# A change to a kernel

A Trainium2 kernel in raw Bass. Each change is traced through the code before it is run; then its result is given, and at the end why.

## The inputs

From the reference program:

~~~python
kernel_name = 'mk_xattn_ffn_d1_seqx_r4_cf60b7'
~~~

The reference program's inputs, by name, type and shape:

~~~text
x: float32 [16, 112, 256]
ctx_1024: float32 [16, 375, 256]
L0_xattn_Wq: float32 [256, 256]
L0_xattn_bq: float32 [256]
L0_xattn_Wk: float32 [256, 256]
L0_xattn_bk: float32 [256]
L0_xattn_Wv: float32 [256, 256]
L0_xattn_bv: float32 [256]
L0_ffn_weight: float32 [256, 256]
L0_ffn_gamma: float32 [256]
L0_ffn_beta: float32 [256]
~~~

## The kernel

This version passes the check below. Lines that stand in the diff are not repeated here, as marked.

~~~python
from contextlib import ExitStack
# ... lines 2 to 8 stand in the diff
P = 128
# ... lines 10 to 16 stand in the diff
    KD = D // P
    KT = 3
    TP = SK // KT
    assert SK == KT * TP and TP <= P and D == KD * P and SQ <= P
    ROWS = B * SQ
    W2 = KD * D
    PAIRS = B // 2
    ctx_rows = ctx.rearrange("b (p j) d -> b p (j d)", j=KT)
    with ExitStack() as stack:
        def sb(name, shape, dt=F32):
            return stack.enter_context(nc.sbuf_tensor(name, shape, dt))
        def bank(name):
            return stack.enter_context(nc.psum_tensor(name, [P, 512], F32))
        def sem(name):
            return stack.enter_context(nc.semaphore(name))
        wqk_sb = sb("wqk_sb", [P, 2 * W2 + KD])
        wvf_sb = sb("wvf_sb", [P, 2 * W2 + 2 * KD])
        bv_all = sb("bv_all", [SQ, D])
# ... lines 35 to 41 stand in the diff
        ident = sb("ident", [P, P])
        ones = sb("ones", [P, P])
# ... lines 44 to 50 stand in the diff
        y_t = sb("y_t", [P, KD, ROWS])
# ... lines 52 to 62 stand in the diff
        stats2 = sb("stats2", [SQ, 2, 6])
        mv1 = sb("mv1", [SQ, 2, 2])
        mv2 = sb("mv2", [SQ, 2, 2])
        ve1 = sb("ve1", [SQ, 2])
        ve2 = sb("ve2", [SQ, 2])
        rstd1 = sb("rstd1", [SQ, 2])
        rstd2 = sb("rstd2", [SQ, 2])
        neg_max = sb("neg_max", [SQ, 2])
        row_sum = sb("row_sum", [SQ, 2])
        inv_sum = sb("inv_sum", [SQ, 2])
        w_abs = sb("w_abs", [P, W2])
        w_sign = sb("w_sign", [P, W2])
        w_sum = sb("w_sum", [P, 1])
        w_delta = sb("w_delta", [P, 1])
        w_kept = sb("w_kept", [P, W2])
        w_count_sum = sb("w_count_sum", [P, 2])
# ... lines 79 to 85 stand in the diff
        act_scale = sb("act_scale", [P, 1])
# ... lines 87 to 127 stand in the diff
            for t in range(first, loop_first):
                tick(t, t % 2)
            with eng.Fori(loop_first // 2, loop_last // 2) as pair:
                tick(2 * pair, 0)
                tick(2 * pair + 1, 1)
            for t in range(loop_last, last):
                tick(t, t % 2)
        def xb(b):
            return x_sb[:, b, :] if isinstance(b, int) else x_sb[:, bass.ds(b, 1), :].rearrange("p o d -> p (o d)")
        def x1b(b):
            return x1_sb[:, b, :] if isinstance(b, int) else x1_sb[:, bass.ds(b, 1), :].rearrange("p o d -> p (o d)")
        def landed(b, par):
            return 16 * (b // 2 + 1) if isinstance(b, int) else 8 * (b - par) + 16
        def y_cols(b, k):
            if isinstance(b, int):
                return y_t[:, k, b * SQ:(b + 1) * SQ]
            return y_t[:, k, bass.ds(b * SQ, SQ)]
        block = stack.enter_context(nc.Block())
        @block.sync
        def _(sp):
            def load_x(n):
                lo, hi = X_PARTS[n]
                sp.dma_start(x_sb[:, lo:hi, :], x[lo:hi].rearrange("b s d -> s b d")).then_inc(x_in[n], 16)
            def load_ctx(b, par):
                at_least(sp, o_t_in_psum, b - 1)
# ... lines 153 to 163 stand in the diff
            with sp.Fori(1, PAIRS) as pair:
                for par in range(2):
                    b = 2 * pair
                    sp.dma_start(ctx_t_sb[:, bass.ds(b + par, 1), :].rearrange("p o n -> p (o n)"),
                                 ctx_t[bass.ds(b + par, 1)].rearrange("o p n -> p (o n)")).then_inc(ctx_t_in[par], 16)
                    at_least(sp, o_t_in_psum, b + par - 1)
# ... lines 170 to 176 stand in the diff
        def _(pool):
            nc.gpsimd.memset(minus_half[:, :], -0.5).then_inc(half_ready, 1)
            nc.gpsimd.memset(eps1[:, :], EPS).then_inc(half_ready, 1)
            nc.gpsimd.memset(eps2[:, :], EPS * EPS / (1.0 + EPS)).then_inc(half_ready, 1)
            nc.gpsimd.memset(ident[:, :], 0.0).then_inc(ident_zero, 1)
# ... lines 182 to 191 stand in the diff
                    at_least(pool, mv1_ready, t + 6)
                    nc.gpsimd.tensor_tensor(ve1[:, p:p + 1], mv1[:, p, 1:2], eps1[:, :], ALU.add).then_inc(ve1_ready, 1)
                    at_least(pool, ve1_ready, t + 6)
                    nc.gpsimd.tensor_tensor(rstd1[:, p:p + 1], ve1[:, p:p + 1], minus_half[:, :], ALU.pow).then_inc(rstd1_ready, 1)
                if have(t, 0, B - 1):
                    at_least(pool, x1_ready, t - 1)
                    nc.gpsimd.tensor_tensor(xbv[:, par, :], xb(t), bv_all[:, :], ALU.add).then_inc(xbv_ready, 1)
                if have(t - 1, 0, B - 1):
                    p = (par + 1) % 2
                    at_least(pool, mv2_ready, t)
                    nc.gpsimd.tensor_tensor(ve2[:, p:p + 1], mv2[:, p, 1:2], eps2[:, :], ALU.add).then_inc(ve2_ready, 1)
                    at_least(pool, ve2_ready, t)
                    nc.gpsimd.tensor_tensor(rstd2[:, p:p + 1], ve2[:, p:p + 1], minus_half[:, :], ALU.pow).then_inc(rstd2_ready, 1)
            for t in range(-5, 0):
# ... lines 206 to 224 stand in the diff
                    at_least(pe, probs_ready, t + 1)
                    at_least(pe, probs_t_ready, t)
                    for j in range(KT):
                        last = nc.tensor.transpose(ps_probs_t[0:TP, j * SQ:(j + 1) * SQ],
                                                   probs[:, par, j * TP:(j + 1) * TP], ident[0:SQ, 0:SQ])
                    last.then_inc(probs_t_in_psum, 1)
                if have(t + 1, 0, B - 1):
                    at_least(pe, q_t_ready, t + 2)
                    at_least(pe, ctx_t_in[other], landed(t + 1, other))
                    at_least(pe, probs_ready, t)
                    for k in range(KD):
                        c = (ctx_t_sb[:, t + 1, k * SK:(k + 1) * SK] if isinstance(t, int) else
                             ctx_t_sb[:, bass.ds(t + 1, 1), k * SK:(k + 1) * SK].rearrange("p o n -> p (o n)"))
                        last = nc.tensor.matmul(ps_scores[other][0:SQ, 0:SK], q_t[:, other, k, :], c,
# ... lines 239 to 262 stand in the diff
                    last.then_inc(xn_t_in_psum, 1)
                if have(t - 3, 0, B - 1):
                    at_least(pe, z_ready, t - 2)
                    at_least(pe, y_t_ready, t - 3)
                    for k in range(KD):
                        last = nc.tensor.transpose(ps_z_t[:, k * SQ:(k + 1) * SQ], z[:, other, k * P:(k + 1) * P],
                                                   ident[0:SQ, 0:SQ])
                    last.then_inc(z_t_in_psum, 1)
# ... lines 271 to 318 stand in the diff
                                   ps_probs_t[0:TP, 0:KT * SQ]).then_inc(probs_t_ready, 1)
                if have(t + 1, 0, B - 1):
                    at_least(act, neg_max_ready, t + 2)
                    at_least(act, inv_sum_ready, t)
                    nc.scalar.activation(probs[:, other, :], ps_scores[other][0:SQ, 0:SK], ACT.Exp,
                                         bias=neg_max[:, other:other + 1],
                                         accum_out=row_sum[:, other:other + 1]).then_inc(probs_ready, 1)
                if have(t + 2, 0, B - 1):
                    at_least(act, q_t_in_psum, t + 3)
                    for m in range(KD):
# ... lines 329 to 363 stand in the diff
                    nc.vector.tensor_scalar(z[:, par, :], x1b(t - 2), mv2[:, par, 0:1], rstd2[:, par:par + 1],
                                            ALU.subtract, ALU.mult).then_inc(z_ready, 1)
                if have(t + 4, 0, B - 1):
                    at_least(dve, rstd1_ready, t + 5)
                    at_least(dve, xn_t_in_psum, t + 3)
                    nc.vector.tensor_scalar(xn[:, par, :], xb(t + 4), mv1[:, par, 0:1], rstd1[:, par:par + 1],
                                            ALU.subtract, ALU.mult).then_inc(xn_ready, 1)
                if have(t + 5, 0, B - 1):
                    if isinstance(t, int):
                        for n, (lo, hi) in enumerate(X_PARTS):
                            if lo == t + 5:
                                dve.wait_ge(x_in[n], 16)
                    nc.vector.bn_stats(stats1[:, other, :], xb(t + 5)).then_inc(stats1_done, 1)
                if have(t + 5, 0, B - 1):
                    at_least(dve, stats1_done, t + 6)
                if have(t + 1, 0, B - 1):
                    at_least(dve, scores_ready, t + 2)
                    nc.vector.tensor_reduce(neg_max[:, other:other + 1], ps_scores[other][0:SQ, 0:SK], AX.X, ALU.max,
                                            negate=True).then_inc(neg_max_ready, 1)
                if have(t + 5, 0, B - 1):
                    nc.vector.bn_aggr(mv1[:, other, :], stats1[:, other, :]).then_inc(mv1_ready, 1)
                if have(t - 1, 0, B - 1):
                    at_least(dve, xbv_ready, t)
                    at_least(dve, inv_sum_ready, t)
                    at_least(dve, att_in_psum, t)
                    nc.vector.scalar_tensor_tensor(out=x1b(t - 1), in0=ps_att[0:SQ, 0:D], scalar=inv_sum[:, other:other + 1],
                                                   in1=xbv[:, other, :], op0=ALU.mult, op1=ALU.add).then_inc(x1_ready, 1)
                    at_least(dve, x1_ready, t)
                if have(t - 4, 0, B - 1):
                    at_least(dve, y_t_ready, t - 3)
                    if isinstance(t, int):
                        src, dst = y_t[:, :, (t - 4) * SQ:(t - 3) * SQ], y_max[:, t - 4:t - 3]
                    else:
                        src, dst = y_t[:, :, bass.ds((t - 4) * SQ, SQ)], y_max[:, bass.ds(t - 4, 1)]
                    nc.vector.tensor_reduce(dst, src, AX.XY, ALU.max, apply_absolute_value=True).then_inc(y_max_ready, 1)
                if have(t - 1, 0, B - 1):
                    nc.vector.bn_stats(stats2[:, other, :], x1b(t - 1)).then_inc(stats2_done, 1)
                    at_least(dve, stats2_done, t)
                if have(t, 0, B - 1):
                    at_least(dve, probs_ready, t + 1)
                    nc.vector.reciprocal(inv_sum[:, par:par + 1], row_sum[:, par:par + 1]).then_inc(inv_sum_ready, 1)
# ... lines 405 to 459 stand in the diff
    import concourse.bacc as bacc
    from concourse.bass_utils import run_bass_kernel_spmd
    B, SQ, D = x.shape
    SK = ctx_1024.shape[1]
    KD, KT = D // P, 3
    def halves(w_t):
        return np.asarray(w_t).reshape(KD, P, -1).transpose(1, 0, 2).reshape(P, -1)
    x = np.asarray(x)
    ctx = np.asarray(ctx_1024)
    ctx_t = ctx.reshape(B, SK // KT, KT, KD, P).transpose(0, 4, 3, 2, 1).reshape(B, P, KD * SK)
    wqk = np.concatenate([np.asarray(L0_xattn_Wq).reshape(P, KD * D), np.asarray(L0_xattn_Wk).reshape(P, KD * D),
                          np.asarray(L0_xattn_bq).reshape(P, KD)], axis=1)
    wvf = np.concatenate([halves(np.asarray(L0_xattn_Wv).T), halves(np.asarray(L0_ffn_weight).T),
                          halves(np.asarray(L0_ffn_gamma)[:, None]), halves(np.asarray(L0_ffn_beta)[:, None])], axis=1)
    arrays = {"x": x, "ctx": ctx, "ctx_t": ctx_t, "wqk": wqk, "wvf": wvf, "bv": np.asarray(L0_xattn_bv)}
    arrays = {n: np.ascontiguousarray(a) for n, a in arrays.items()}
    nc = bacc.Bacc("TRN2", target_bir_lowering=False, num_devices=1)
    args = [nc.dram_tensor(n, a.shape, mybir.dt.from_np(a.dtype), kind="ExternalInput").ap() for n, a in arrays.items()]
    out = nc.dram_tensor("out", x.shape, F32, kind="ExternalOutput").ap()
    cross_attention_then_ternary_ffn(nc, *args, out)
    return run_bass_kernel_spmd(nc, [arrays], core_ids=[0]).results[0]["out"]
~~~

## The check

Each version is built for the chip and then run in the instruction-level simulator with its race detector on. The run must end, and the outputs must be finite and agree with the reference within bounds. A version can fail by a data race, a semaphore race, a deadlock, NaN or inf, wrong values, a read of memory that it has not written, or a refusal by the build. The simulator fills memory that was never written with NaN and refuses most reads of bytes that still belong to an earlier tile.

## Change 1, to the kernel above

~~~diff
--- before.py
+++ after.py
@@ -2,7 +2,9 @@
 import concourse.bass as bass
 from concourse import mybir
 F32 = mybir.dt.float32
+F32R = mybir.dt.float32r
 BF16 = mybir.dt.bfloat16
+F16 = mybir.dt.float16
 ALU = mybir.AluOpType
 ACT = mybir.ActivationFunctionType
 AX = mybir.AxisListType
@@ -10,7 +12,8 @@
 EPS = 1e-5
 QMAX = 127.0
 THRESHOLD = 0.7
-ROUND = 1.5 * 2.0 ** 23
+OFFSET = 1536.0
+ROUND = 1.5 * 2.0 ** 23 + 0x6600
 def cross_attention_then_ternary_ffn(nc, x, ctx, ctx_t, wqk, wvf, bv, out):
     B, SQ, D = x.shape
     SK = ctx.shape[1]
@@ -35,7 +38,7 @@
         wq = wqk_sb[:, 0:W2].rearrange("p (k d) -> p k d", k=KD)
         wk = wqk_sb[:, W2:2 * W2].rearrange("p (k d) -> p k d", k=KD)
         bq = wqk_sb[:, 2 * W2:2 * W2 + KD]
-        wv_t = wvf_sb[:, 0:W2].rearrange("p (k d) -> p k d", k=KD)
+        wv_t = wvf_sb[:, 0:W2]
         w_t = wvf_sb[:, W2:2 * W2]
         gamma = wvf_sb[:, 2 * W2:2 * W2 + KD]
         beta = wvf_sb[:, 2 * W2 + KD:2 * W2 + 2 * KD]
@@ -44,7 +47,8 @@
         minus_half = sb("minus_half", [SQ, 1])
         eps1, eps2 = sb("eps1", [SQ, 1]), sb("eps2", [SQ, 1])
         gamma_n = sb("gamma_n", [P, KD])
-        qk_w = sb("qk_w", [P, KD, D])
+        qk_hi, qk_lo = sb("qk_hi", [P, KD, D], F32R), sb("qk_lo", [P, KD, D], F32R)
+        wv_hi, wv_lo = sb("wv_hi", [P, KD, D], F32R), sb("wv_lo", [P, KD, D], F32R)
         qk_b = sb("qk_b", [P, KD])
         x_sb = sb("x_sb", [SQ, B, D])
         x1_sb = sb("x1_sb", [SQ, B, D])
@@ -52,11 +56,11 @@
         ctx_t_sb = sb("ctx_t_sb", [P, B, KD * SK])
         ctx_sb = sb("ctx_sb", [TP, 2, KT, D])
         xn = sb("xn", [SQ, 2, D])
-        xn_t = sb("xn_t", [P, KD, SQ])
+        xn_t_hi, xn_t_lo = sb("xn_t_hi", [P, KD * SQ], F32R), sb("xn_t_lo", [P, KD * SQ], F32R)
         q_t = sb("q_t", [P, 2, KD, SQ])
         probs = sb("probs", [SQ, 2, SK])
         probs_t = sb("probs_t", [TP, 2, KT, SQ])
-        o_t = sb("o_t", [P, KD, SQ])
+        o_t_hi, o_t_lo = sb("o_t_hi", [P, KD * SQ], F32R), sb("o_t_lo", [P, KD * SQ], F32R)
         xbv = sb("xbv", [SQ, 2, D])
         z = sb("z", [SQ, 2, D])
         stats1 = sb("stats1", [SQ, 2, 6])
@@ -79,7 +83,10 @@
         w_max1 = sb("w_max1", [P, 1])
         w_inv = sb("w_inv", [P, 1])
         w_alpha = sb("w_alpha", [P, 1])
-        w_q = sb("w_q", [P, KD, D], BF16)
+        w_q = sb("w_q", [P, KD, D], F16)
+        w_q_sum = sb("w_q_sum", [1, 2, D], F16)
+        ones_16 = sb("ones_16", [P, 1], F16)
+        minus_offset = sb("minus_offset", [1, SQ], F16)
         y_max = sb("y_max", [P, B])
         y_max_p = sb("y_max_p", [P, 1])
         y_max_1 = sb("y_max_1", [1, 1])
@@ -87,41 +94,54 @@
         act_inv = sb("act_inv", [P, 1])
         out_scale = sb("out_scale", [P, 1])
         round_c = sb("round_c", [P, 1])
-        y_r = sb("y_r", [P, 2, KD, 2 * SQ])
-        y_q = sb("y_q", [P, KD, ROWS], BF16)
+        y_r = sb("y_r", [P, KD, ROWS])
+        y_q = y_r[:, :, :].bitcast(F16).rearrange("p k (s h) -> p k s h", h=2)[:, :, :, 0]
+        ffn_sb = sb("ffn_sb", [SQ, 2, 2, D])
         out_sb = sb("out_sb", [SQ, B, D])
         ps_scores = [bank("ps_scores0"), bank("ps_scores1")]
         ps_probs_t, ps_o_t, ps_att = bank("ps_probs_t"), bank("ps_o_t"), bank("ps_att")
         ps_xn_t, ps_q_t, ps_z_t = bank("ps_xn_t"), bank("ps_q_t"), bank("ps_z_t")
-        ps_tail = [ps_scores[0], ps_scores[1], ps_probs_t, ps_o_t, ps_att, ps_xn_t, ps_q_t, ps_z_t]
+        ROUND_BY = {"act": (0, 3, 5, 7), "dve": (1,), "pool": (2, 4, 6)}
+        FINISH_BY = {"dve": (0, 1, 2, 4, 5, 7), "pool": (3, 6)}
+        ps_tail = [ps_scores[0], ps_scores[1], ps_probs_t, ps_xn_t, ps_q_t, ps_o_t, ps_att, ps_z_t]
+        TAIL_EARLY = 6
+        WARM_UP = 8
         wqk_in, wvf_in, bv_in = sem("wqk_in"), sem("wvf_in"), sem("bv_in")
         x_in = [sem("x_in0"), sem("x_in1"), sem("x_in2")]
         X_PARTS = [(0, 2), (2, 6), (6, B)]
         ctx_t_in = [sem("ctx_t_in0"), sem("ctx_t_in1")]
         ctx_in = [sem("ctx_in0"), sem("ctx_in1")]
         ones_ready, ident_zero, ident_ready = sem("ones_ready"), sem("ident_zero"), sem("ident_ready")
-        half_ready = sem("half_ready")
-        qk_in_psum, qk_ready = sem("qk_in_psum"), sem("qk_ready")
+        half_ready, consts_ready = sem("half_ready"), sem("consts_ready")
+        qk_in_psum, qk_b_in_psum = sem("qk_in_psum"), sem("qk_b_in_psum")
+        qk_hi_ready, qk_lo_ready, qk_b_ready = sem("qk_hi_ready"), sem("qk_lo_ready"), sem("qk_b_ready")
+        wv_hi_ready, wv_lo_ready = sem("wv_hi_ready"), sem("wv_lo_ready")
         stats1_done, mv1_ready, ve1_ready, rstd1_ready = sem("stats1_done"), sem("mv1_ready"), sem("ve1_ready"), sem("rstd1_ready")
-        xn_ready, xn_t_in_psum, xn_t_ready = sem("xn_ready"), sem("xn_t_in_psum"), sem("xn_t_ready")
+        xn_ready, xn_t_in_psum, xn_t_hi_ready, xn_t_lo_ready = sem("xn_ready"), sem("xn_t_in_psum"), sem("xn_t_hi_ready"), sem("xn_t_lo_ready")
         q_t_in_psum, q_t_ready = sem("q_t_in_psum"), sem("q_t_ready")
         scores_ready, neg_max_ready, probs_ready = sem("scores_ready"), sem("neg_max_ready"), sem("probs_ready")
         probs_t_in_psum, probs_t_ready = sem("probs_t_in_psum"), sem("probs_t_ready")
-        o_t_in_psum, o_t_ready = sem("o_t_in_psum"), sem("o_t_ready")
+        o_t_in_psum, o_t_hi_ready, o_t_lo_ready = sem("o_t_in_psum"), sem("o_t_hi_ready"), sem("o_t_lo_ready")
         att_in_psum, inv_sum_ready, xbv_ready, x1_ready = sem("att_in_psum"), sem("inv_sum_ready"), sem("xbv_ready"), sem("x1_ready")
         stats2_done, mv2_ready, ve2_ready, rstd2_ready = sem("stats2_done"), sem("mv2_ready"), sem("ve2_ready"), sem("rstd2_ready")
         z_ready, z_t_in_psum, y_t_ready, y_max_ready = sem("z_ready"), sem("z_t_in_psum"), sem("y_t_ready"), sem("y_max_ready")
         w_abs_ready, w_sign_ready, w_total_in_psum = sem("w_abs_ready"), sem("w_sign_ready"), sem("w_total_in_psum")
         w_delta_ready, w_kept_ready, w_counts_in_psum = sem("w_delta_ready"), sem("w_kept_ready"), sem("w_counts_in_psum")
         gamma_n_ready = sem("gamma_n_ready")
+        w_q_sum_in_psum, w_q_sum_ready = sem("w_q_sum_in_psum"), sem("w_q_sum_ready")
         w_step, w_alpha_ready = sem("w_step"), sem("w_alpha_ready")
         max_step, max_row_in_psum, max_all_in_psum = sem("max_step"), sem("max_row_in_psum"), sem("max_all_in_psum")
         inv_ready, out_scale_ready = sem("inv_ready"), sem("out_scale_ready")
-        rounded, y_q_ready, ffn_in_psum, out_ready, stored = sem("rounded"), sem("y_q_ready"), sem("ffn_in_psum"), sem("out_ready"), sem("stored")
+        rounded = {"act": sem("rounded_act"), "dve": sem("rounded_dve"), "pool": sem("rounded_pool")}
+        finished = {"dve": sem("finished_dve"), "pool": sem("finished_pool")}
+        ffn_in_psum, ffn_scaled, stored = sem("ffn_in_psum"), sem("ffn_scaled"), sem("stored")
         def at_least(eng, semaphore, n):
             if isinstance(n, int) and n <= 0:
                 return
             eng.wait_ge(semaphore, n)
+        def after_pair(semaphores, by, n):
+            name = next(e for e, pairs in by.items() if n in pairs)
+            return semaphores[name], by[name].index(n) + 1
         def have(b, lo, hi):
             return not isinstance(b, int) or lo <= b <= hi
         def ticks(eng, first, loop_first, loop_last, last, tick):
@@ -153,11 +173,11 @@
                 sp.dma_start(ctx_sb[:, par, :, :].rearrange("p j d -> p (j d)"), ctx_rows[b]).then_inc(ctx_in[par], 16)
             load_x(0)
             sp.dma_start(wqk_sb[:, :], wqk).then_inc(wqk_in, 16)
+            load_x(1)
             sp.dma_start(ctx_t_sb[:, 0, :], ctx_t[0]).then_inc(ctx_t_in[0], 16)
-            load_x(1)
+            sp.dma_start(wvf_sb[:, :], wvf).then_inc(wvf_in, 16)
             sp.dma_start(ctx_t_sb[:, 1, :], ctx_t[1]).then_inc(ctx_t_in[1], 16)
             load_ctx(0, 0)
-            sp.dma_start(wvf_sb[:, :], wvf).then_inc(wvf_in, 16)
             sp.dma_start(bv_all[:, :], bv.partition_broadcast(SQ)).then_inc(bv_in, 16)
             load_ctx(1, 1)
             load_x(2)
@@ -170,7 +190,7 @@
                     sp.dma_start(ctx_sb[:, par, :, :].rearrange("p j d -> p (j d)"),
                                  ctx_rows[bass.ds(b + par, 1)].rearrange("o p n -> p (o n)")).then_inc(ctx_in[par], 16)
             for n in range(PAIRS):
-                sp.wait_ge(out_ready, n + 1)
+                sp.wait_ge(*after_pair(finished, FINISH_BY, n))
                 sp.dma_start(out[2 * n:2 * n + 2].rearrange("b s d -> s b d"), out_sb[:, 2 * n:2 * n + 2, :]).then_inc(stored, 16)
             sp.wait_ge(stored, 16 * PAIRS)
         @block.gpsimd
@@ -182,10 +202,10 @@
             pool.wait_ge(ident_zero, 1)
             nc.gpsimd.affine_select(out=ident[:, :], in_=ident[:, :], compare_op=ALU.not_equal, fill=1.0,
                                     base=0, pattern=[[-1, P]], channel_multiplier=1).then_inc(ident_ready, 1)
-            nc.gpsimd.memset(ones[:, :], 1.0).then_inc(ones_ready, 1)
-            nc.gpsimd.memset(round_c[:, :], ROUND).then_inc(ones_ready, 1)
+            nc.gpsimd.memset(round_c[:, :], ROUND).then_inc(consts_ready, 1)
+            nc.gpsimd.memset(ones_16[:, :], 1.0).then_inc(consts_ready, 1)
+            nc.gpsimd.memset(minus_offset[:, :], -OFFSET).then_inc(consts_ready, 1)
             pool.wait_ge(half_ready, 3)
-            pool.wait_ge(bv_in, 16)
             def tick(t, par):
                 if have(t + 5, 0, B - 1):
                     p = (par + 1) % 2
@@ -206,19 +226,19 @@
                 tick(t, t % 2)
             for part in x_in:
                 pool.wait_ge(part, 16)
+            pool.wait_ge(bv_in, 16)
             ticks(pool, 0, 2, 10, B + 1, tick)
+            pool.wait_ge(inv_ready, 1)
+            for n in ROUND_BY["pool"]:
+                cols = slice(2 * n * SQ, 2 * (n + 1) * SQ)
+                nc.gpsimd.tensor_scalar(y_r[:, :, cols], y_t[:, :, cols], act_inv[:, :], ROUND, ALU.mult, ALU.add)\
+                  .then_inc(rounded["pool"], 1)
+            for i, n in enumerate(FINISH_BY["pool"]):
+                pool.wait_ge(ffn_scaled, i + 1)
+                nc.gpsimd.tensor_tensor(out_sb[:, 2 * n:2 * n + 2, :], ffn_sb[:, i % 2, :, :], x1_sb[:, 2 * n:2 * n + 2, :],
+                                        ALU.add).then_inc(finished["pool"], 1)
         @block.tensor
         def _(pe):
-            pe.wait_ge(wqk_in, 16)
-            for m in range(KD):
-                for k in range(KD):
-                    nc.tensor.matmul(ps_scores[m][:, 0:D], wq[:, k, m * P:(m + 1) * P], wk[:, k, :],
-                                     start=(k == 0), stop=(k == KD - 1))
-            for m in range(KD):
-                for k in range(KD):
-                    last = nc.tensor.matmul(ps_att[:, m:m + 1], wk[:, k, m * P:(m + 1) * P], bq[:, k:k + 1],
-                                            start=(k == 0), stop=(k == KD - 1))
-            last.then_inc(qk_in_psum, 1)
             def tick(t, par):
                 other = (par + 1) % 2
                 if have(t, 0, B - 1):
@@ -239,24 +259,28 @@
                                                 start=(k == 0), stop=(k == KD - 1))
                     last.then_inc(scores_ready, 1)
                 if have(t - 1, 0, B - 1):
-                    at_least(pe, o_t_ready, t)
-                    if isinstance(t, int) and t == 1:
-                        pe.wait_ge(wvf_in, 16)
+                    at_least(pe, o_t_lo_ready, t)
                     at_least(pe, x1_ready, t - 1)
                     for k in range(KD):
-                        last = nc.tensor.matmul(ps_att[0:SQ, 0:D], o_t[:, k, :], wv_t[:, k, :],
-                                                start=(k == 0), stop=(k == KD - 1))
+                        rows = slice(k * SQ, (k + 1) * SQ)
+                        for i, (o, w) in enumerate(((o_t_hi, wv_hi), (o_t_hi, wv_lo), (o_t_lo, wv_hi))):
+                            last = nc.tensor.matmul(ps_att[0:SQ, 0:D], o[:, rows], w[:, k, :],
+                                                    start=(k == 0 and i == 0), stop=(k == KD - 1 and i == 2))
                     last.then_inc(att_in_psum, 1)
                 if have(t + 2, 0, B - 1):
-                    at_least(pe, xn_t_ready, t + 3)
+                    at_least(pe, xn_t_lo_ready, t + 3)
                     at_least(pe, q_t_ready, t + 2)
                     for m in range(KD):
                         for k in range(KD):
-                            last = nc.tensor.matmul(ps_q_t[:, m * SQ:(m + 1) * SQ], qk_w[:, k, m * P:(m + 1) * P],
-                                                    xn_t[:, k, :], start=(k == 0), stop=(k == KD - 1))
+                            rows = slice(k * SQ, (k + 1) * SQ)
+                            for i, (w, xt) in enumerate(((qk_hi, xn_t_hi), (qk_hi, xn_t_lo), (qk_lo, xn_t_hi))):
+                                last = nc.tensor.matmul(ps_q_t[:, m * SQ:(m + 1) * SQ], w[:, k, m * P:(m + 1) * P],
+                                                        xt[:, rows], start=(k == 0 and i == 0),
+                                                        stop=(k == KD - 1 and i == 2))
                     last.then_inc(q_t_in_psum, 1)
                 if have(t + 3, 0, B - 1):
                     at_least(pe, xn_ready, t + 4)
+                    at_least(pe, xn_t_lo_ready, t + 3)
                     for k in range(KD):
                         last = nc.tensor.transpose(ps_xn_t[:, k * SQ:(k + 1) * SQ], xn[:, other, k * P:(k + 1) * P],
                                                    ident[0:SQ, 0:SQ])
@@ -271,48 +295,76 @@
                 if have(t, 0, B - 1):
                     at_least(pe, probs_t_ready, t + 1)
                     at_least(pe, ctx_in[par], landed(t, par))
-                    at_least(pe, o_t_ready, t)
+                    at_least(pe, o_t_lo_ready, t)
                     for m in range(KD):
                         for j in range(KT):
                             last = nc.tensor.matmul(ps_o_t[:, m * SQ:(m + 1) * SQ], ctx_sb[:, par, j, m * P:(m + 1) * P],
                                                     probs_t[:, par, j, :], start=(j == 0), stop=(j == KT - 1))
                     last.then_inc(o_t_in_psum, 1)
+            pe.wait_ge(ones_ready, 1)
+            for _ in range(WARM_UP):
+                nc.tensor.matmul(ps_z_t[:, 0:P], ones[:, :], ones[:, :], start=True, stop=True)
             pe.wait_ge(ident_ready, 1)
-            pe.wait_ge(qk_ready, 3)
-            for t in range(-3, 0):
-                tick(t, t % 2)
+            tick(-3, 1)
+            pe.wait_ge(wqk_in, 16)
+            for m in range(KD):
+                for k in range(KD):
+                    last = nc.tensor.matmul(ps_scores[m][:, 0:D], wq[:, k, m * P:(m + 1) * P], wk[:, k, :],
+                                            start=(k == 0), stop=(k == KD - 1))
+                last.then_inc(qk_in_psum, 1)
+            for m in range(KD):
+                for k in range(KD):
+                    last = nc.tensor.matmul(ps_att[:, m:m + 1], wk[:, k, m * P:(m + 1) * P], bq[:, k:k + 1],
+                                            start=(k == 0), stop=(k == KD - 1))
+            last.then_inc(qk_b_in_psum, 1)
+            pe.wait_ge(qk_lo_ready, KD)
+            tick(-2, 0)
+            pe.wait_ge(qk_b_ready, 1)
+            tick(-1, 1)
             pe.wait_ge(w_abs_ready, 1)
-            pe.wait_ge(ones_ready, 2)
-            nc.tensor.matmul(ps_att[:, 0:1], ones[:, :], w_sum[:, :], start=True, stop=True).then_inc(w_total_in_psum, 1)
-            pe.wait_ge(w_kept_ready, 2)
-            nc.tensor.matmul(ps_att[:, 2:4], ones[:, :], w_count_sum[:, :], start=True, stop=True).then_inc(w_counts_in_psum, 1)
+            nc.tensor.matmul(ps_z_t[:, 0:1], ones[:, :], w_sum[:, :], start=True, stop=True).then_inc(w_total_in_psum, 1)
             tick(0, 0)
+            pe.wait_ge(wv_lo_ready, 1)
+            tick(1, 1)
+            tick(2, 0)
+            pe.wait_ge(w_kept_ready, 3)
+            nc.tensor.matmul(ps_z_t[:, 2:4], ones[:, :], w_count_sum[:, :], start=True, stop=True).then_inc(w_counts_in_psum, 1)
+            pe.wait_ge(consts_ready, 3)
+            for k in range(KD):
+                last = nc.tensor.matmul(ps_z_t[0:1, D:2 * D], ones_16[:, :], w_q[:, k, :], start=(k == 0), stop=(k == KD - 1))
+            last.then_inc(w_q_sum_in_psum, 1)
             pe.wait_ge(w_alpha_ready, 1)
-            tick(1, 1)
-            ticks(pe, 2, 4, 12, B + 3, tick)
+            pe.wait_ge(w_q_sum_ready, 2)
+            tick(3, 1)
+            ticks(pe, 4, 4, 12, B + 3, tick)
+            def take_off_offset(n):
+                nc.tensor.matmul(ps_tail[n][0:SQ, :], minus_offset[:, :], w_q_sum[:, :, :].rearrange("p b d -> p (b d)"),
+                                 start=True, stop=False, skip_group_check=True)
+            for n in range(TAIL_EARLY):
+                take_off_offset(n)
             pe.wait_ge(max_step, 1)
             nc.tensor.transpose(ps_att[0:1, 0:P], y_max_p[:, :], ident[:, :]).then_inc(max_row_in_psum, 1)
             pe.wait_ge(max_step, 2)
-            nc.tensor.matmul(ps_o_t[:, 0:1], ones[0:1, :], y_max_1[:, :], start=True, stop=True).then_inc(max_all_in_psum, 1)
-            pe.wait_ge(w_kept_ready, 3)
-            pe.wait_ge(out_scale_ready, 1)
+            nc.tensor.matmul(ps_z_t[:, 0:1], ones[0:1, :], y_max_1[:, :], start=True, stop=True).then_inc(max_all_in_psum, 1)
             for n in range(PAIRS):
-                pe.wait_ge(y_q_ready, n + 1)
+                if n == TAIL_EARLY:
+                    pe.wait_ge(out_scale_ready, 1)
+                if n >= TAIL_EARLY:
+                    take_off_offset(n)
+                pe.wait_ge(*after_pair(rounded, ROUND_BY, n))
                 for b in (2 * n, 2 * n + 1):
                     for k in range(KD):
                         last = nc.tensor.matmul(ps_tail[n][0:SQ, (b % 2) * D:(b % 2 + 1) * D],
                                                 y_q[:, k, b * SQ:(b + 1) * SQ], w_q[:, k, :],
-                                                start=(k == 0), stop=(k == KD - 1))
+                                                start=False, stop=(b % 2 == 1 and k == KD - 1), skip_group_check=True)
                 last.then_inc(ffn_in_psum, 1)
         @block.scalar
         def _(act):
-            act.wait_ge(qk_in_psum, 1)
-            for m in range(KD):
-                nc.scalar.copy(qk_w[:, m, :], ps_scores[m][:, 0:D]).then_inc(qk_ready, 1)
-            nc.scalar.copy(qk_b[:, :], ps_att[:, 0:KD]).then_inc(qk_ready, 1)
-            act.wait_ge(qk_ready, 3)
             def tick(t, par):
                 other = (par + 1) % 2
+                if have(t - 1, 0, B - 1):
+                    at_least(act, o_t_in_psum, t)
+                    nc.scalar.copy(o_t_hi[:, :], ps_o_t[:, 0:KD * SQ]).then_inc(o_t_hi_ready, 1)
                 if have(t, 0, B - 1):
                     at_least(act, probs_t_in_psum, t + 1)
                     nc.scalar.copy(probs_t[:, par, :, :].rearrange("p j s -> p (j s)"),
@@ -329,35 +381,53 @@
                         last = nc.scalar.activation(q_t[:, par, m, :], ps_q_t[:, m * SQ:(m + 1) * SQ], ACT.Identity,
                                                     bias=qk_b[:, m:m + 1])
                     last.then_inc(q_t_ready, 1)
+                if have(t + 3, 0, B - 1):
+                    at_least(act, xn_t_in_psum, t + 4)
+                    nc.scalar.copy(xn_t_hi[:, :], ps_xn_t[:, 0:KD * SQ]).then_inc(xn_t_hi_ready, 1)
                 if have(t - 3, 0, B - 1):
                     at_least(act, z_t_in_psum, t - 2)
                     for k in range(KD):
                         last = nc.scalar.activation(y_cols(t - 3, k), ps_z_t[:, k * SQ:(k + 1) * SQ], ACT.Identity,
                                                     bias=beta[:, k:k + 1], scale=gamma_n[:, k:k + 1])
                     last.then_inc(y_t_ready, 1)
-            for t in range(-3, -1):
-                tick(t, t % 2)
+            tick(-3, 1)
+            for m in range(KD):
+                act.wait_ge(qk_in_psum, m + 1)
+                nc.scalar.copy(qk_hi[:, m, :], ps_scores[m][:, 0:D]).then_inc(qk_hi_ready, 1)
+            act.wait_ge(qk_b_in_psum, 1)
+            nc.scalar.copy(qk_b[:, :], ps_att[:, 0:KD]).then_inc(qk_b_ready, 1)
+            act.wait_ge(qk_b_ready, 1)
+            tick(-2, 0)
             act.wait_ge(wvf_in, 16)
             nc.scalar.activation(w_abs[:, :], w_t, ACT.Abs, accum_out=w_sum[:, :]).then_inc(w_abs_ready, 1)
+            tick(-1, 1)
+            nc.scalar.copy(wv_hi[:, :, :].rearrange("p k d -> p (k d)"), wv_t).then_inc(wv_hi_ready, 1)
             nc.scalar.activation(w_sign[:, :], w_t, ACT.Sign).then_inc(w_sign_ready, 1)
             nc.scalar.mul(gamma_n[:, :], gamma, (1.0 + EPS) ** -0.5).then_inc(gamma_n_ready, 1)
             act.wait_ge(gamma_n_ready, 1)
-            for t in range(-1, 2):
-                tick(t, t % 2)
-            ticks(act, 2, 4, 12, B + 3, tick)
+            ticks(act, 0, 4, 12, B + 3, tick)
             act.wait_ge(inv_ready, 1)
-            act.wait_ge(ones_ready, 2)
-            for n in range(PAIRS):
-                at_least(act, y_q_ready, n - 1)
-                nc.scalar.activation(y_r[:, n % 2, :, :], y_t[:, :, 2 * n * SQ:2 * (n + 1) * SQ], ACT.Identity,
-                                     bias=round_c[:, :], scale=act_inv[:, :]).then_inc(rounded, 1)
+            act.wait_ge(consts_ready, 3)
+            def scale_ffn(i, n):
+                act.wait_ge(ffn_in_psum, n + 1)
+                nc.scalar.activation(ffn_sb[:, i, :, :].rearrange("p b d -> p (b d)"), ps_tail[n][0:SQ, :], ACT.Copy,
+                                     scale=out_scale[0:SQ, :]).then_inc(ffn_scaled, 1)
+            for n in ROUND_BY["act"]:
+                cols = slice(2 * n * SQ, 2 * (n + 1) * SQ)
+                nc.scalar.activation(y_r[:, :, cols], y_t[:, :, cols], ACT.Identity,
+                                     bias=round_c[:, :], scale=act_inv[:, :]).then_inc(rounded["act"], 1)
+            act.wait_ge(out_scale_ready, 1)
+            for i, n in enumerate(FINISH_BY["pool"]):
+                scale_ffn(i, n)
         @block.vector
         def _(dve):
+            nc.vector.memset(ones[:, :], 1.0).then_inc(ones_ready, 1)
             def tick(t, par):
                 other = (par + 1) % 2
                 if have(t - 1, 0, B - 1):
-                    at_least(dve, o_t_in_psum, t)
-                    nc.vector.tensor_copy(o_t[:, :, :].rearrange("p k s -> p (k s)"), ps_o_t[:, 0:KD * SQ]).then_inc(o_t_ready, 1)
+                    at_least(dve, o_t_hi_ready, t)
+                    nc.vector.tensor_tensor(o_t_lo[:, :], ps_o_t[:, 0:KD * SQ], o_t_hi[:, :].bitcast(F32),
+                                            ALU.subtract).then_inc(o_t_lo_ready, 1)
                 if have(t - 2, 0, B - 1):
                     at_least(dve, rstd2_ready, t - 1)
                     at_least(dve, z_t_in_psum, t - 3)
@@ -405,55 +475,65 @@
                 if have(t - 1, 0, B - 1):
                     nc.vector.bn_aggr(mv2[:, other, :], stats2[:, other, :]).then_inc(mv2_ready, 1)
                 if have(t + 3, 0, B - 1):
-                    at_least(dve, xn_t_in_psum, t + 4)
-                    at_least(dve, q_t_in_psum, t + 3)
-                    nc.vector.tensor_copy(xn_t[:, :, :].rearrange("p k s -> p (k s)"), ps_xn_t[:, 0:KD * SQ]).then_inc(xn_t_ready, 1)
-            for t in range(-5, 0):
+                    at_least(dve, xn_t_hi_ready, t + 4)
+                    nc.vector.tensor_tensor(xn_t_lo[:, :], ps_xn_t[:, 0:KD * SQ], xn_t_hi[:, :].bitcast(F32),
+                                            ALU.subtract).then_inc(xn_t_lo_ready, 1)
+            for t in range(-5, -2):
                 tick(t, t % 2)
+            for m in range(KD):
+                dve.wait_ge(qk_hi_ready, m + 1)
+                nc.vector.tensor_tensor(qk_lo[:, m, :], ps_scores[m][:, 0:D], qk_hi[:, m, :].bitcast(F32),
+                                        ALU.subtract).then_inc(qk_lo_ready, 1)
+            tick(-2, 0)
+            tick(-1, 1)
+            dve.wait_ge(wv_hi_ready, 1)
+            nc.vector.tensor_tensor(wv_lo[:, :, :].rearrange("p k d -> p (k d)"), wv_t,
+                                    wv_hi[:, :, :].rearrange("p k d -> p (k d)").bitcast(F32), ALU.subtract).then_inc(wv_lo_ready, 1)
+            tick(0, 0)
             dve.wait_ge(w_total_in_psum, 1)
-            nc.vector.tensor_scalar(w_delta[:, :], ps_att[:, 0:1], 1.0 / (D * D), THRESHOLD, ALU.mult, ALU.mult).then_inc(w_delta_ready, 1)
+            nc.vector.tensor_scalar(w_delta[:, :], ps_z_t[:, 0:1], 1.0 / (D * D), THRESHOLD, ALU.mult, ALU.mult).then_inc(w_delta_ready, 1)
             dve.wait_ge(w_delta_ready, 1)
             nc.vector.tensor_scalar(w_kept[:, :], w_abs[:, :], w_delta[:, :], None, ALU.is_gt, ALU.add,
                                     accum_out=w_count_sum[:, 0:1]).then_inc(w_kept_ready, 1)
+            tick(1, 1)
             dve.wait_ge(w_kept_ready, 1)
             nc.vector.scalar_tensor_tensor(out=w_kept[:, :], in0=w_abs[:, :], scalar=w_delta[:, :], in1=w_abs[:, :],
                                            op0=ALU.is_gt, op1=ALU.mult, accum_out=w_count_sum[:, 1:2]).then_inc(w_kept_ready, 1)
             dve.wait_ge(w_sign_ready, 1)
             nc.vector.scalar_tensor_tensor(out=w_q[:, :, :].rearrange("p k d -> p (k d)"), in0=w_abs[:, :], scalar=w_delta[:, :],
                                            in1=w_sign[:, :], op0=ALU.is_gt, op1=ALU.mult).then_inc(w_kept_ready, 1)
+            tick(2, 0)
             dve.wait_ge(w_counts_in_psum, 1)
-            nc.vector.tensor_scalar(w_max1[:, :], ps_att[:, 2:3], 1.0, None, ALU.max).then_inc(w_step, 1)
+            nc.vector.tensor_scalar(w_max1[:, :], ps_z_t[:, 2:3], 1.0, None, ALU.max).then_inc(w_step, 1)
+            dve.wait_ge(w_q_sum_in_psum, 1)
+            for i in range(2):
+                nc.vector.tensor_copy(w_q_sum[:, i, :], ps_z_t[0:1, D:2 * D]).then_inc(w_q_sum_ready, 1)
             dve.wait_ge(w_step, 1)
             nc.vector.reciprocal(w_inv[:, :], w_max1[:, :]).then_inc(w_step, 1)
             dve.wait_ge(w_step, 2)
-            nc.vector.tensor_tensor(w_alpha[:, :], ps_att[:, 3:4], w_inv[:, :], ALU.mult).then_inc(w_alpha_ready, 1)
-            for t in range(0, 2):
-                tick(t, t % 2)
-            ticks(dve, 2, 4, 10, B + 4, tick)
+            nc.vector.tensor_tensor(w_alpha[:, :], ps_z_t[:, 3:4], w_inv[:, :], ALU.mult).then_inc(w_alpha_ready, 1)
+            tick(3, 1)
+            ticks(dve, 4, 4, 10, B + 4, tick)
             dve.wait_ge(y_max_ready, B)
             nc.vector.tensor_reduce(y_max_p[:, :], y_max[:, :], AX.X, ALU.max).then_inc(max_step, 1)
             dve.wait_ge(max_row_in_psum, 1)
             nc.vector.tensor_reduce(y_max_1[:, :], ps_att[0:1, 0:P], AX.X, ALU.max).then_inc(max_step, 1)
             dve.wait_ge(max_all_in_psum, 1)
-            nc.vector.tensor_scalar(act_scale[:, :], ps_o_t[:, 0:1], 1e-8, 1.0 / QMAX, ALU.max, ALU.mult).then_inc(max_step, 1)
+            nc.vector.tensor_scalar(act_scale[:, :], ps_z_t[:, 0:1], 1e-8, 1.0 / QMAX, ALU.max, ALU.mult).then_inc(max_step, 1)
             dve.wait_ge(max_step, 3)
             nc.vector.reciprocal(act_inv[:, :], act_scale[:, :]).then_inc(inv_ready, 1)
             nc.vector.tensor_tensor(out_scale[:, :], act_scale[:, :], w_alpha[:, :], ALU.mult).then_inc(out_scale_ready, 1)
+            dve.wait_ge(inv_ready, 1)
             dve.wait_ge(out_scale_ready, 1)
-            def quantise(n):
-                dve.wait_ge(rounded, n + 1)
-                nc.vector.tensor_scalar(y_q[:, :, 2 * n * SQ:2 * (n + 1) * SQ], y_r[:, n % 2, :, :], ROUND, None,
-                                        ALU.subtract).then_inc(y_q_ready, 1)
-            def finish(n):
+            for n in ROUND_BY["dve"]:
+                cols = slice(2 * n * SQ, 2 * (n + 1) * SQ)
+                nc.vector.tensor_scalar(y_r[:, :, cols], y_t[:, :, cols], act_inv[:, :], ROUND, ALU.mult, ALU.add)\
+                  .then_inc(rounded["dve"], 1)
+            for n in FINISH_BY["dve"]:
                 dve.wait_ge(ffn_in_psum, n + 1)
                 nc.vector.scalar_tensor_tensor(out=out_sb[:, 2 * n:2 * n + 2, :], in0=ps_tail[n][0:SQ, :].rearrange("p (b d) -> p b d", b=2),
                                                scalar=out_scale[0:SQ, :], in1=x1_sb[:, 2 * n:2 * n + 2, :],
-                                               op0=ALU.mult, op1=ALU.add).then_inc(out_ready, 1)
-            for n in range(PAIRS + 1):
-                if n < PAIRS:
-                    quantise(n)
-                if n >= 1:
-                    finish(n - 1)
+                                               op0=ALU.mult, op1=ALU.add).then_inc(finished["dve"], 1)
 def kernel(x, ctx_1024, L0_xattn_Wq, L0_xattn_bq, L0_xattn_Wk, L0_xattn_bk, L0_xattn_Wv, L0_xattn_bv,
            L0_ffn_weight, L0_ffn_gamma, L0_ffn_beta):
     import numpy as np
~~~

### Trace

1. Hunks in order.
- Constants: F32R and F16 added; OFFSET 1536; ROUND gains 0x6600.
- Buffers: `wv_t` flat; hi/lo F32R pairs for qk, wv, xn_t and o_t; `w_q` F16; `w_q_sum`, `ones_16`, `minus_offset` and `ffn_sb` new; `y_q` becomes an F16 view of `y_r`.
- `ps_tail` reordered; work tables ROUND_BY and FINISH_BY; semaphores split per stage and per engine.
- SP: load order changed; stores wait on `finished`.
- Pool: constants moved, the `bv_in` wait moved, tail rounding and finishing added.
- PE: split matmuls, warm-up, new setup order, the weight statistics moved from `ps_att` to `ps_z_t`, a column sum, offset removal in the tail.
- ACT and DVE: hi copies and lo subtractions, setup interleaved with ticks, tail shares.

2. Does the rounding trick give right numbers? 1.5·2^23 + 26112 is an integer below 2^24, so it is exact in fp32. The low half of the sum is 0x6600 + q. As fp16, 0x6600 is 1024 + 512 = 1536 with step 1 up to 2048, and |q| ≤ 127 stays inside. `[:, :, :, 0]` takes the low half. The matmul then gives Σ(1536 + q)w, and `minus_offset` times `w_q_sum` takes off 1536·Σw. With two blocks of 128 rows, Σw is at most 256 in size, exact in fp16, and the products stay below 2^24. Values hold.

3. Are the accumulation flags right in the tail? `take_off_offset` has `start=True` over `[0:SQ, :]`, the whole bank, so all its bits are cleared and then set. Both batches follow with `start=False` and add. Nothing else starts a group in that bank between. For n = 6 (`ps_att`) and n = 7 (`ps_z_t`) the offset comes after `out_scale_ready`, hence after the max reads. Holds.

4. Are banks 0 to 5 free at the early offset with B = 16? The scores banks: tick 15 waited `probs_ready` 16. `ps_probs_t`: `probs_t_ready` 16 in tick 15. `ps_xn_t`: `xn_t_lo_ready` 16 in tick 13. `ps_q_t`: `q_t_ready` 16 in tick 14. `ps_o_t`: `o_t_lo_ready` 16 in tick 16, and DVE's lo comes after ACT's hi. All free.

5. hi/lo buffers: is `xn_t_hi` overwritten while PE reads it? ACT at tick t waits `q_t_in_psum` t+3 earlier in the same tick, the count for the last reader; DVE's lo waits on ACT's hi. The removed DVE wait on `q_t_in_psum` is therefore covered. `o_t_hi` for t-1 waits `o_t_in_psum` t, incremented by matmuls that PE issues after att(t-2); the Trainium skill's TensorE page says matmuls complete in program order. ACT reads `ps_xn_t` and `ps_o_t` first and DVE only after the hi semaphore, so the two engines do not share a bank there.

6. Setup order by hand. PE tick(-3) needs `xn_ready` 1 from DVE tick(-4). ACT tick(-3) gives `xn_t_hi_ready` 1 and DVE tick(-3) gives lo 1. PE's qk products raise `qk_in_psum` to 1 then 2; ACT copies, DVE subtracts, PE passes `qk_lo_ready` 2. Tick(-2): `xn_ready` 2 came from DVE tick(-3). Tick(-1): scores(0) with `q_t_ready` 1 from ACT tick(-2); `ps_scores[0]` was released by `qk_lo_ready`. `w_total` follows `w_abs_ready`. PE tick(1) needs `wv_lo_ready`, given before DVE tick(0). PE tick(2) needs `o_t_lo_ready` 2 from DVE tick(2); the weight-statistics steps before it need from other engines only `w_total` and ACT's sign. No cycle.

7. Memory and operands. `ones` is written by DVE first and PE waits `ones_ready`; `round_c`, `ones_16` and `minus_offset` are covered by `consts_ready` 3. Pool's new operands are all SBUF; both sides of each split matmul are F32R. `wv_t` reaches DVE through `wv_hi_ready`, after ACT's `wvf_in`. Pool's ticks before 0 do not touch `bv_all`, so the later `bv_in` wait suffices.

8. `ps_z_t` as statistics bank, step by step. PE writes column 0, and DVE reads it for `w_delta`; the next PE write waits `w_kept_ready` 3, later on DVE. Ordered. Then PE issues
`nc.tensor.matmul(ps_z_t[:, 2:4], ...).then_inc(w_counts_in_psum, 1)`, `pe.wait_ge(consts_ready, 3)`, and `matmul(ps_z_t[0:1, D:2 * D], ones_16...)` for two k.
DVE does `dve.wait_ge(w_counts_in_psum, 1)` and `tensor_scalar(w_max1, ps_z_t[:, 2:3], ...)`. What keeps PE's column sum from running during this read? `consts_ready` is raised by Pool near the start and says nothing about DVE. `w_step` is waited for by DVE alone. `w_q_sum_in_psum` orders later DVE reads after the matmul, not the `w_max1` read. Nothing orders the pair.

9. Do they share memory in the sense that counts? The bytes are disjoint: columns 2 and 256 to 511. The bank is one, and partition 0 puts both in quadrant 0. The Trainium skill's PSUM page says a TensorE write and a VectorE read in one bank and quadrant at once raise `PSUM_COLLISION`, disjoint columns included, and that `start` clears bits over the whole bank. The overlap window is open as soon as DVE is idle at its wait when the counts land. If DVE is still ending tick(2), the read may come after the sum, so a check by time alone could miss it.

10. Later accesses to the bank. The two `w_q_sum` copies and the `w_alpha` read follow `w_q_sum_in_psum`; PE's z transpose in tick(3) follows `w_alpha_ready` and `w_q_sum_ready` 2. Clean.

11. Tail: PE waits on the rounding engine's own count per pair, for example n = 3 needs act 2. `ffn_sb` has two slots and two uses. DVE reads bank n while PE writes others. SP waits each finisher by count; no cycle, since rounding precedes finishing on every engine.

12. Weighing: the arithmetic, the deadlock order and the reuse of buffers all close. One pair stays open: the `w_max1` read of `ps_z_t` against the column-sum matmul in the same bank and quadrant. The forecast is a PSUM bank conflict, with doubt because the bytes are disjoint and the overlap depends on timing.

Verdict before the run: it fails with a data race (chance of passing: 42 in 100).

### Result

The version failed with a semaphore race.

~~~text
SemaphoreRace: PE (I-316) waits for semaphore $106 ctx_t_in0 >= 16, which can be met by SP (I-55) (incremented it to 16) and also by SP (I-79) (incremented it to 32): on hardware the wait may pass after either.
~~~

## Trying a fix

PE I-316 is likely the wait of `tick(-1, 1)` for `ctx_t_in[0]` at 16. I-55 loads `ctx_t[0]`; I-79 is the `Fori` copy of `ctx_t[2]`, raising the count from 16 to 32. SP has waited on nothing before I-79, so its increment is not ordered after PE's wait or I-55's. The likely trigger is `load_x(1)` moved ahead of `ctx_t[0]`: PE reaches this wait through DVE's `x_in[1]` wait, and that load formerly stood behind I-55 on the queue. A repair can order I-79 behind I-55's full count. A wait on SP before the loop does so and keeps the new load order. Later copies need none: SP waits `o_t_in_psum` 1 before `ctx_t[3]` and 2 before `ctx_t[4]`, and PE's earlier waits precede those counts.

~~~diff
--- before.py
+++ after.py
@@ -182,4 +182,5 @@
             load_ctx(1, 1)
             load_x(2)
+            sp.wait_ge(ctx_t_in[0], 16)
             with sp.Fori(1, PAIRS) as pair:
                 for par in range(2):
~~~

Before the loop only I-55 can raise `ctx_t_in[0]`, so SP's wait is unambiguous and every increment of I-79 follows all 16 that PE counts. No deadlock arises: the awaited load depends on no engine and all the setup loads are already issued. The remaining risk is step 8's pair, the `w_max1` read beside the column sum in `ps_z_t`, which this message may have hidden; its bytes are disjoint, so a pass is somewhat more likely. Chance of passing: 70 in 100.

The patched version failed with a data race.

~~~text
PsumBankConflict: PSUM bank conflict (core 0): DVE READ(ps_z_t) and the earlier PE WRITE(ps_z_t) both use PSUM bank 7, partitions 0-31, and nothing orders them: the earlier instruction is PE instruction #139 and engine DVE is only synchronized with PE instructions through #137. Two engines may not access one 2048-byte PSUM bank within the same 32-partition quadrant at the same time, reads included and whether or not their bytes overlap (here partitions 0-0 on PE and 0-127 on DVE): the bank is one single-ported RAM per partition and the hardware does not arbitrate. On trn2 the NEFF runs to completion and NRT reports TRAINIUM_NC_ERROR_TYPE_PSUM_COLLISION (NRT_EXEC_COMPLETED_WITH_ERR, code 1004), a colliding read can return corrupted data and a colliding Activation or DVE write is mostly dropped; measured for every pairing of a PE write, an Activation read or write and a DVE read or write in one block, clean across quadrants and across banks. Order the two with a semaphore wait, or put them on different banks. (neuron-cc's scheduler fences such pairs, in a pass concourse does not run; T
~~~

### A second try, on top of the first

The run no longer reports the semaphore race; the fault it hid now shows, which step 8 found. In the message, the conflict is DVE's read of `ps_z_t` against PE instruction #139, while DVE is synchronized with PE only through #137. The latter is likely the `ps_z_t[:, 2:4]` matmul behind `w_counts_in_psum`, and #138 and #139 the two column-sum matmuls. Partitions 0-0 on PE and 0-127 on DVE fit that write and the `w_max1` read in bank 7. The change put the column sum into this bank with only a wait for `consts_ready` between the `ps_z_t[:, 2:4]` matmul and it. The repair can order the pair or put the two on different banks; here it orders them. DVE already waits `w_q_sum_in_psum`, one line too late; moving that wait before the `w_max1` read suffices and adds no semaphore use. The message is cut after "T".

~~~diff
--- before.py
+++ after.py
@@ -506,6 +506,6 @@
             tick(2, 0)
             dve.wait_ge(w_counts_in_psum, 1)
+            dve.wait_ge(w_q_sum_in_psum, 1)
             nc.vector.tensor_scalar(w_max1[:, :], ps_z_t[:, 2:3], 1.0, None, ALU.max).then_inc(w_step, 1)
-            dve.wait_ge(w_q_sum_in_psum, 1)
             for i in range(2):
                 nc.vector.tensor_copy(w_q_sum[:, i, :], ps_z_t[0:1, D:2 * D]).then_inc(w_q_sum_ready, 1)
~~~

All DVE reads of the statistics now follow both column-sum matmuls, and PE's next write to `ps_z_t` waits `w_alpha_ready` and `w_q_sum_ready` 2, which come after those reads. No cycle arises, since the column sum needs only `w_kept_ready` 3, given earlier on DVE, and Pool's constants. Columns 2 and 3 keep their data, because `start` clears bits only. A further fault in the tail could still have been hidden. Chance of passing: 85 in 100.

The patched version passed the check.

The runs confirm both orderings: the semaphore race went with SP's wait, and the bank conflict with the moved DVE wait; neither was run on a chip. The patch cures both faults. It gives up issuing the `ctx_t[2]` load before `ctx_t[0]` lands, and the overlap of the `w_max1` read with the column sum. "All DVE reads of the statistics now follow" is false: `w_delta` reads column 0 earlier, which is safe because PE's next write to the bank waits for `w_kept_ready` 3, raised later on DVE. That moving `load_x(1)` set off the race was not tested alone.

## Why change 1 failed

The first rule is the checker's: when the waiting engine does not already know that the counted load has landed, another load's increment of 16 that the wait did not count is safe only if it is ordered after the wait or after the counted increments. The Trainium skill's DMA page agrees: two DMAs in flight on one semaphore can fill a count before the first has landed, so a chip could read stale `ctx_t_sb`.

No direct wait protected these lines before the change. Indirectly, `load_x(1)` stood behind the `ctx_t[0]` load, and DVE's `x_in[1]` wait preceded the `xn_t_ready` count that PE needed in tick(-2). The skill's page calls a semaphore increment a strongly ordered write, behind earlier writes of its DMA engine. So PE likely already had that load ordered before its wait; this was not run separately.

The second rule is the one that step 9 takes from the PSUM page: two engines on one bank and quadrant need an order, even with disjoint bytes. On a chip the pair could collide. Before the change there was no column sum, and the statistics lay in `ps_att`.

The trace in hindsight. No step counted what SP's loads add to the `ctx_t_in` semaphores. Step 1 wrote "load order changed" and left it there. Step 6 ran tick(-1) with `q_t_ready` 1 and the bank release, but skipped the next line, `at_least(pe, ctx_t_in[other], landed(t + 1, other))`. Counting the `ctx_t_in[0]` increments that SP can issue before it blocks gives 16 and 32, with no wait between. That count was the same before the change, so it only names the wait to examine; with the order that the move of `load_x(1)` took from PE's earlier waits, the fault could be seen before the run.

Steps 8 and 9 found a second fault, which the first one hid. The second run reported it, and the patched version orders the pair. The verdict's data race was therefore real, but the semaphore race came first. Step 12 was wrong to say that one pair stays open, since the `ctx_t_in[0]` wait was open too.

To carry over. When a change reorders loads or moves their consumers, list for each DMA semaphore every increment the issuing queue can start before it blocks. If two can be in flight while a wait asks for the first count, that wait alone does not identify the first load; look also for any order that another load's semaphore gave before the move.
